# A change to a kernel

A Trainium2 kernel in raw Bass. Each change is traced through the code before it is run; then its result is given, and at the end why.

## The inputs

From the reference program:

~~~python
kernel_name = 'mk_adj_resnorm_d2_adj_256_1b742d'
_drawn_inputs = setup_inputs
def setup_inputs(seed: int = 0):
    np.random.seed(seed)
    _w = jnp.asarray
    def _rec_inputs():
        import jax
        import jax.numpy as jnp
        _gk = jax.random.key(seed)
        x = -0.0005207 + 1.001 * jax.random.normal(jax.random.fold_in(_gk, 1), (8192, 256), jnp.float32)
        _a = jax.random.bernoulli(jax.random.fold_in(_gk, 2), 0.00390625, (8192, 8192))
        _af = _a.astype(jnp.float32)
        _af = _af * jax.random.uniform(jax.random.fold_in(_gk, 3), (8192, 8192), jnp.float32, 0.05, 0.999999)
        adj = _af
        return x, adj
    x, adj = _rec_inputs()
    def _L0_gnn_setup():
        import jax, jax.numpy as jnp
        import numpy as np
        N = 8192
        D = 256
        DENSITY = 0.02
        key = jax.random.key(seed)
        k1, k2, k3, k4 = jax.random.split(key, 4)
        inputs = jax.random.normal(k1, (N, D), dtype=jnp.float32)
        vals = jax.random.uniform(k2, (N, N), dtype=jnp.float32, minval=0.1, maxval=1.0)
        mask = jax.random.uniform(k3, (N, N), dtype=jnp.float32) < DENSITY
        adj = jnp.where(mask, vals, 0.0)
        H_v = 0.1 * jax.random.normal(k4, (D, 1), dtype=jnp.float32)
        return {'inputs': inputs, 'adj': adj, 'H_v': H_v}
    _L0_gnn_all = _L0_gnn_setup()
    _L0_gnn_in = {k: v for k, v in _L0_gnn_all.items() if k in ('H_v', )}
    del _L0_gnn_all
    def _L1_gnn_setup():
        import jax, jax.numpy as jnp
        import numpy as np
        N = 8192
        D_IN = 256
        D_OUT = 256
        key = jax.random.key(seed)
        k1, k2, k3 = jax.random.split(key, 3)
        x = jax.random.normal(k1, (N, D_IN), dtype=jnp.float32)
        adj = jax.random.uniform(k2, (N, N), dtype=jnp.float32)
        W = jax.random.normal(k3, (D_OUT, D_IN), dtype=jnp.float32) * (1.0 / np.sqrt(D_IN))
        return {'x': x, 'adj': adj, 'W': W}
    _L1_gnn_all = _L1_gnn_setup()
    _L1_gnn_in = {k: v for k, v in _L1_gnn_all.items() if k in ('W', )}
    del _L1_gnn_all
    return {
        "x": x,
        "adj": adj,
        "L0_gnn_H_v": _L0_gnn_in["H_v"],
        "L1_gnn_W": _L1_gnn_in["W"],
    }
def setup_inputs(seed=0):
    import zlib
    import numpy as np
    out = dict(_drawn_inputs(seed))
    spreads = {}
    factors = {}
    for name, (base, spread) in spreads.items():
        noise = np.random.default_rng([zlib.crc32(name.encode()), seed]).standard_normal(out[name].shape)
        drawn = base * np.exp(spread * noise) if base else spread * noise
        out[name] = jnp.asarray(drawn.astype(out[name].dtype))
    for name, factor in factors.items():
        out[name] = (out[name] * factor).astype(out[name].dtype)
    return out
~~~

## The kernel

This version passes the check below. Parts that the changes do not touch are left out, as marked.

~~~python
from contextlib import ExitStack
import math
import concourse.bass as bass
from concourse import mybir
ALU = mybir.AluOpType
ACT = mybir.ActivationFunctionType
F32 = mybir.dt.float32
F16 = mybir.dt.float16
BF16 = mybir.dt.bfloat16
I32 = mybir.dt.int32
AX_X = mybir.AxisListType.X
P = 128
N = 8192
D = 256
NB = N // P
GROUP = 1024
TILES = GROUP // P
STEPS = N // GROUP
LOAD = 2048
LOADS = N // LOAD
SLOTS = 3
RING = 4
QUARTERS = 4
QUARTER = NB // QUARTERS
# ... lines 25 to 30 stand in the diff
    return SLOTS * r + off
def ahead(off, t, k, steps):
    more, k = divmod(k + steps, STEPS)
    return off + more, does(t, more), k
def does(t, lag):
    return t is None or 0 <= t + lag < NB
def graph_network(nc, x, adj, h_v, w, out):
    scores_row = nc.dram_tensor("scores_row", (NB, P), F32).ap()
    y_rows = nc.dram_tensor("y_rows", (N, ROW), F32).ap()
    x1_rows = nc.dram_tensor("x1_rows", (N, ROW), F32).ap()
    with ExitStack() as ctx:
        ident = ctx.enter_context(nc.sbuf_tensor("ident", [P, P], F32))
        least_sum = ctx.enter_context(nc.sbuf_tensor("least_sum", [P, 1], F32))
        attention_layer(nc, x, adj, h_v, scores_row, y_rows, ident, least_sum)
        convolution_layer(nc, adj, w, y_rows, x1_rows, out, ident, least_sum)
def attention_layer(nc, x, adj, h_v, scores_row, y_rows, ident, least_sum):
# ... lines 47 to 50 left out
    with ExitStack() as ctx:
        def sb(name, shape, dt):
            return ctx.enter_context(nc.sbuf_tensor(name, shape, dt))
        def sem(name):
            return ctx.enter_context(nc.semaphore(name))
        x_parts = sb("x_parts", [P, NB, 2, D], F16)
        scores = sb("scores", [P, N], F32)
# ... lines 58 to 82 left out
        ones = early[0:1, 3 * D:3 * D + P]
        squares = sb("squares", [P, QUARTERS], F32)
        top = sb("top", [P, 1], F32)
        small = sb("small", [1, 8], F32)
        gains = sb("gains", [P, 2], F32)
        turned = [ctx.enter_context(nc.psum_tensor(f"turned{i}", [P, GROUP], F32)) for i in range(2)]
        acc = [ctx.enter_context(nc.psum_tensor(f"acc{i}", [P, 2 * D], F32)) for i in range(SLOTS)]
        scores_turned, top_turned, spread = acc[1], acc[2][:, 0:P], acc[2][:, P:P + 2]
# ... lines 91 to 98 left out
        scores_in = [sem(f"scores_in{i}") for i in range(LOADS)]
        squared = sem("squared")
        topped = sem("topped")
        top_turn = sem("top_turn")
        bound_ready = sem("bound_ready")
        rooted = sem("rooted_bound")
        chain = sem("prepare_chain")
        gain_pair = sem("gain_pair")
        gain_spread = sem("gain_spread")
        gains_ready = sem("gains_ready")
        x_high = sem("x_high")
        x_low = sem("x_low")
        loaded = [sem(f"loaded{i}") for i in range(SLOTS * LOADS)]
# ... lines 112 to 136 left out
        PAIRS = STEPS // 2
        HIGH_BY_ACT = [k for k in range(1, STEPS, 2) if k not in HIGH_BY_DVE]
        LOW_BY_POOL = [k for k in range(1, STEPS, 2) if k not in LOW_BY_DVE]
        def periods(eng, period):
            for t in (-3, -2, -1, 0):
                period(0, t, t)
            with eng.Fori(0, 20) as r:
                for off in (1, 2, 3):
                    period(r, off, None)
            for t in (61, 62, 63, 64):
                period(0, t, t)
        def static_below(r, g, n):
            return isinstance(r, int) and g < n
        def await_dma_turned(eng, r, off, k):
            eng.wait_ge(dma_turned[k % RING], 32 * (2 * value(r, off) + k // RING + 1))
        def low_place(off, k):
            return logits[:, off % SLOTS, k * GROUP:k * GROUP + GROUP // 2].bitcast(F16)
        def await_part(eng, by_dve, dve_steps, by_other, other_steps, r, off, k):
# ... lines 155 to 171 left out
            def load(r, off, c):
                sp.dma_start(logits[:, off % SLOTS, c * LOAD:(c + 1) * LOAD],
                             adj[bass.ds(value(r, off) * P, P), c * LOAD:(c + 1) * LOAD]
                             ).then_inc(loaded[(off % SLOTS) * LOADS + c], 16)
# ... lines 176 to 241 left out
            def period(r, off, t):
                for k in range(STEPS):
                    o, there, _ = ahead(off, t, k, SCALE_AHEAD)
                    if there:
                        part = logits[:, o % SLOTS, k * GROUP:(k + 1) * GROUP]
                        if t == -2 and k % 2 == 0:
                            pool.wait_ge(scores_in[k // 2], 16)
                        pool.wait_ge(marked, STEPS * value(r, o) + k + 1)
                        pool.wait_ge(adj_summed, STEPS * value(r, o) + k + 1)
                        pool.tensor_tensor(part, part, scores[:, k * GROUP:(k + 1) * GROUP],
                                           ALU.mult).then_inc(scaled, 1)
                    o, there, kk = ahead(off, t, k, PARTS_AHEAD)
                    if there and kk in LOW_BY_POOL:
                        subtract_high(pool, r, o, kk).then_inc(low_by_pool, 1)
# ... lines 256 to 294 left out
            def period(r, off, t):
                for k in range(STEPS):
                    o, there, kk = ahead(off, t, k, MARK_AHEAD)
                    if there:
                        sum_adj(r, o, kk)
                    if t == -2 and k % 2 == 1:
                        x_high_part(k // 2)
                    o, there, kk = ahead(off, t, k, PE_AHEAD)
                    if there and kk % 2 == 0:
                        high_from_psum(r, o, kk)
                    o, there, kk = ahead(off, t, k, PARTS_AHEAD)
                    if there and kk in HIGH_BY_ACT:
                        to, of = make_high(act, r, o, kk)
                        act.activation(to, of, ACT.Copy).then_inc(high_by_act, 1)
                    o, there, kk = ahead(off, t, k, EXP_AHEAD)
                    if there:
                        exponentiate(r, o, kk)
            periods(act, period)
        @block.vector
        def _(dve):
# ... lines 315 to 355 left out
            def mark(r, off, k):
# ... lines 357 to 361 left out
                dve.tensor_scalar(absent[:, k % 2, :], logits[:, u, k * GROUP:(k + 1) * GROUP],
                                  0.0, MASKED, ALU.is_equal, ALU.mult).then_inc(marked, 1)
            def mask(r, off, k):
                u, g = off % SLOTS, STEPS * value(r, off) + k
                part = logits[:, u, k * GROUP:(k + 1) * GROUP]
# ... lines 367 to 372 left out
            def finish_max(r, off):
# ... lines 374 to 382 left out
                dve.tensor_scalar(exp_bias[:, u:u + 1], row_max[:, u:u + 1], -1.0, EXP_SHIFT,
                                  ALU.mult, ALU.add).then_inc(bias_ready, 1)
            def low_from_psum(r, off, k):
                dve.wait_ge(hi_ready, PAIRS * value(r, off) + k // 2 + 1)
                dve.tensor_tensor(wT_lo[:, k % RING, :], turned[k // 2 % 2][:, :],
                                  wT_hi[:, k % RING, :], ALU.subtract).then_inc(lo_ready, 1)
            def finish_block(r, off):
                u, b = off % SLOTS, value(r, off)
                def follows(ins, n):
                    ins.then_inc(tail, 1)
                    dve.wait_ge(tail, TAIL_STEPS * b + n)
# ... lines 394 to 415 left out
                dve.sem_inc(slots_free, 1)
            def period(r, off, t):
# ... lines 418 to 441 left out
        def _(pe):
            pe.wait_ge(ident_ready, 1)
            pe.wait_ge(scored, NB)
            pe.transpose(scores_turned[0:NB, 0:P], score_cols, ident[:, :]
                         ).then_inc(scores_turn, 1)
            pe.wait_ge(topped, 1)
            pe.transpose(top_turned[0:1, :], top[:, 0:1], ident[:, :]).then_inc(top_turn, 1)
            pe.wait_ge(gain_pair, 1)
            pe.matmul(spread, ones, small[:, 6:8], start=True, stop=True
                      ).then_inc(gain_spread, 1)
            def turn(r, off, k):
# ... lines 453 to 456 left out
                for i in range(TILES):
                    at = k * GROUP + i * P
                    mm = pe.transpose(turned[k // 2 % 2][:, i * P:(i + 1) * P],
                                      logits[:, off % SLOTS, at:at + P], ident[:, :])
                mm.then_inc(pe_turned, 1)
            def period(r, off, t):
                if does(t, 0):
# ... lines 464 to 466 left out
                for k in range(STEPS):
# ... lines 468 to 470 left out
                    if not does(t, 0):
                        continue
                    if k % 2 == 0:
                        pe.wait_ge(lo_ready, PAIRS * value(r, off) + k // 2 + 1)
                    else:
                        await_dma_turned(pe, r, off, k)
                    for i in range(TILES):
                        j = k * TILES + i
                        tile = slice(i * P, (i + 1) * P)
                        pe.matmul(acc[off % SLOTS][:, :], wT_hi[:, k % RING, tile],
                                  x_parts[:, j, :, :].rearrange("p a d -> p (a d)"),
                                  start=(j == 0), stop=(j == NB - 1), skip_group_check=True)
                        mm = pe.matmul(acc[off % SLOTS][:, D:2 * D], wT_lo[:, k % RING, tile],
                                       x_parts[:, j, 0, :], start=False, stop=(j == NB - 1),
                                       skip_group_check=True)
                    mm.then_inc(multiplied, 1)
# ... lines 487 to 497 stand in the diff
        def sem(name):
            return ctx.enter_context(nc.semaphore(name))
        w_in = sb("w_in", [P, 2, D], F32)
        w_square = sb("w_square", [P, 2, D], F32)
        w_norms = sb("w_norms", [P, 2], F32)
        extremes = sb("extremes", [P, 2], F32)
        small = sb("small1", [1, 8], F32)
# ... lines 505 to 520 stand in the diff
        chain = sem("gain_chain")
        extremes_ready = sem("extremes_ready")
        extremes_turn = sem("extremes_turn")
        bound_squared = sem("bound_squared")
        bound_ready = sem("bound_ready")
        gain_pair = sem("gain_pair1")
# ... lines 527 to 595 stand in the diff
            def follows(ins):
                links[0] += 1
# ... lines 598 to 696 stand in the diff
    PARTS_AHEAD, DMA_AHEAD, PE_AHEAD = 4, 3, 2
    with ExitStack() as ctx:
        def sb(name, shape, dt):
# ... lines 700 to 710 stand in the diff
        x1 = sb("x1_again", [P, SLOTS, ROW], F32)
        own = sb("own", [P, D], F32)
        carrier = sb("carrier1", [P, 1], F32)
        total_lo = sb("total_lo", [P, D], F32)
        total = sb("total", [P, D], F32)
# ... lines 716 to 720 left out
        root = sb("root1", [P, 1], F32)
        rstd = sb("rstd1", [P, 1], F32)
        result = sb("result", [P, SLOTS, D], F32)
        turned = [ctx.enter_context(nc.psum_tensor(f"a_turned{i}", [P, 2 * GROUP], F16)) for i in range(2)]
        acc = [ctx.enter_context(nc.psum_tensor(f"a_acc{i}", [P, 2 * D], F32)) for i in range(SLOTS)]
        loaded = [sem(f"a_loaded{i}") for i in range(SLOTS * LOADS)]
        x1_loaded = [sem(f"x1_loaded{i}") for i in range(SLOTS)]
        ident16_ready = sem("ident16_ready")
        topped = sem("a_topped")
# ... lines 730 to 740 left out
        rooted = sem("a_rooted")
        tail = sem("a_tail")
        slots_free = sem("a_slots_free")
        carried = sem("carried")
        stored = sem("stored")
        result_free = sem("result_free")
# ... lines 747 to 753 stand in the diff
                    period(r, off, None)
            for t in (61, 62, 63, 64):
                period(0, t, t)
        def transposed_by(eng, r, off, k):
            if k in BY_PE:
                eng.wait_ge(pe_turned, len(BY_PE) * value(r, off) + PE_ORDER.index(k) + 1)
            else:
                same = [j for j in BY_DMA if j % RING == k % RING]
                eng.wait_ge(dma_turned[k % RING],
                            16 * (len(same) * value(r, off) + same.index(k) + 1))
        block = ctx.enter_context(nc.Block())
        @block.sync
        def _(sp):
            sp.sem_inc(result_free, SLOTS)
            def load(r, off, c):
                sp.dma_start(rows[:, off % SLOTS, c * LOAD:(c + 1) * LOAD],
                             adj[bass.ds(value(r, off) * P, P), c * LOAD:(c + 1) * LOAD]
                             ).then_inc(loaded[(off % SLOTS) * LOADS + c], 16)
            def turn(r, off, k):
                g = STEPS * value(r, off) + k
                sp.wait_ge(lo_ready, g + 1)
                sp.sem_inc(carried, 1)
                if not (isinstance(r, int) and g < RING):
                    sp.wait_ge(multiplied, g - RING + 1)
                    sp.sem_inc(carried, 1)
                sp.dma_start_transpose(
                    aT[:, k % RING, :, :].rearrange("p a (t i) -> p (a t) i", i=P),
# ... lines 781 to 791 stand in the diff
                                 ).then_inc(x1_loaded[off % SLOTS], 16)
                for k in range(STEPS):
# ... lines 794 to 799 stand in the diff
                    if k == 5 and does(t, -1):
                        b = value(r, off - 1)
                        sp.wait_ge(tail, TAIL_STEPS * b + TAIL_STEPS)
                        sp.dma_start(out[bass.ds(b * P, P), :], result[:, (off - 1) % SLOTS, :]
                                     ).then_inc(stored, 16)
                if does(t, -1):
                    sp.wait_ge(stored, 16 * value(r, off))
                    sp.sem_inc(result_free, 1)
            periods(sp, period)
        @block.scalar
        def _(act):
            def high_part(r, off, k):
# ... lines 812 to 814 left out
                if not (isinstance(r, int) and g < RING):
                    transposed_by(act, r, off + (k - RING) // STEPS, (k - RING) % STEPS)
                act.activation(parts[:, k % RING, 0, :], rows[:, u, k * GROUP:(k + 1) * GROUP],
                               ACT.Copy, scale=scale[:, u:u + 1]).then_inc(hi_ready, 1)
            def evacuate(r, off, k):
# ... lines 820 to 822 left out
                if not (isinstance(r, int) and g < RING):
                    act.wait_ge(multiplied, g - RING + 1)
                act.activation(aT[:, k % RING, :, :].rearrange("p a j -> p (a j)"),
                               turned[BY_PE[k]][:, :], ACT.Copy).then_inc(evacuated, 1)
            def period(r, off, t):
                for k in range(STEPS):
                    o, there, kk = ahead(off, t, k, PARTS_AHEAD)
                    if there:
                        high_part(r, o, kk)
                    o, there, kk = ahead(off, t, k, PE_AHEAD)
                    if there and kk in BY_PE:
                        evacuate(r, o, kk)
                    if does(t, -1) and k == 3:
                        u, b = (off - 1) % SLOTS, value(r, off - 1)
                        act.wait_ge(totalled, b + 1)
                        act.wait_ge(x1_loaded[u], 16 * (r + (off - 1) // SLOTS + 1))
                        act.activation(message[:, u, :], total[:, :], ACT.Relu,
                                       scale=x1[:, u, D + 1:D + 2]).then_inc(message_ready, 1)
                    if does(t, -1) and k == 4:
                        act.wait_ge(varied, value(r, off - 1) + 1)
                        act.activation(root[:, :], mean_var[:, 1:2], ACT.Sqrt,
                                       bias=eps[:, 0:1]).then_inc(rooted, 1)
            periods(act, period)
        @block.vector
        def _(dve):
            dve.sem_inc(slots_free, SLOTS)
            dve.tensor_copy(ident16[:, :], ident[:, :]).then_inc(ident16_ready, 1)
            dve.memset(eps[:, :], EPS)
# ... lines 851 to 857 stand in the diff
                u, b = off % SLOTS, value(r, off)
# ... lines 859 to 865 stand in the diff
                follows(dve.tensor_scalar(top[:, u, 1:2].bitcast(I32), top[:, u, 0:1].bitcast(I32),
                                          0x7F800000, None, ALU.bitwise_and), 3)
                follows(dve.reciprocal(top[:, u, 2:3], top[:, u, 1:2]), 4)
                dve.tensor_scalar(inv_scale[:, u:u + 1], top[:, u, 1:2], 1.0 / X_TOP, None, ALU.mult)
                dve.tensor_scalar(scale[:, u:u + 1], top[:, u, 2:3], X_TOP, None,
                                  ALU.mult).then_inc(scale_ready, 1)
            def low_part(r, off, k):
# ... lines 873 to 875 left out
                dve.scalar_tensor_tensor(out=parts[:, k % RING, 1, :],
                                         in0=rows[:, u, k * GROUP:(k + 1) * GROUP],
                                         scalar=scale[:, u:u + 1], in1=parts[:, k % RING, 0, :],
                                         op0=ALU.mult, op1=ALU.subtract).then_inc(lo_ready, 1)
            def add_parts(r, off):
                u, b = off % SLOTS, value(r, off)
                hi = support[:, bass.ds(b, 1), 0, :].rearrange("p a d -> p (a d)")
                lo = support[:, bass.ds(b, 1), 1, :].rearrange("p a d -> p (a d)")
                dve.tensor_tensor(own[:, :], hi, lo, ALU.add).then_inc(tail, 1)
                dve.wait_ge(multiplied, STEPS * b + STEPS)
                dve.wait_ge(tail, TAIL_STEPS * b + 1)
                dve.scalar_tensor_tensor(out=total_lo[:, :], in0=acc[u][:, D:2 * D],
                                         scalar=inv_scale[:, u:u + 1], in1=own[:, :],
                                         op0=ALU.mult, op1=ALU.add).then_inc(tail, 1)
                dve.wait_ge(tail, TAIL_STEPS * b + 2)
                dve.scalar_tensor_tensor(out=total[:, :], in0=acc[u][:, 0:D],
                                         scalar=inv_scale[:, u:u + 1], in1=total_lo[:, :],
                                         op0=ALU.mult, op1=ALU.add).then_inc(totalled, 1)
            def add_residual(r, off):
                u, b = off % SLOTS, value(r, off)
                dve.wait_ge(message_ready, b + 1)
                dve.tensor_tensor(y[:, :], message[:, u, :], x1[:, u, 0:D],
                                  ALU.add).then_inc(tail, 1)
# ... lines 899 to 903 left out
            def normalise(r, off):
                u, b = off % SLOTS, value(r, off)
                dve.wait_ge(rooted, b + 1)
                dve.reciprocal(rstd[:, :], root[:, :]).then_inc(tail, 1)
                dve.wait_ge(tail, TAIL_STEPS * b + 5)
                dve.wait_ge(result_free, b + 1)
                dve.tensor_scalar(result[:, u, :], y[:, :], mean_var[:, 0:1], rstd[:, 0:1],
# ... lines 911 to 921 stand in the diff
                            add_parts(r, off - 1)
                        if k == 3:
# ... lines 924 to 930 stand in the diff
        def _(pe):
            pe.wait_ge(ident16_ready, 1)
            def turn(r, off, k):
                m = len(BY_PE) * value(r, off) + PE_ORDER.index(k)
                since = next(n for n in range(1, len(BY_PE) + 1)
                             if BY_PE[PE_ORDER[(PE_ORDER.index(k) - n) % len(BY_PE)]] == BY_PE[k])
                pe.wait_ge(lo_ready, STEPS * value(r, off) + k + 1)
                if not (isinstance(r, int) and m < since):
                    pe.wait_ge(evacuated, m - since + 1)
                for i in range(2 * TILES):
                    a, at = i // TILES, i % TILES * P
                    mm = pe.transpose(turned[BY_PE[k]][:, i * P:(i + 1) * P],
                                      parts[:, k % RING, a, at:at + P], ident16[:, :])
                mm.then_inc(pe_turned, 1)
# ... lines 945 to 949 left out
            def period(r, off, t):
                if does(t, 0):
                    pe.wait_ge(slots_free, value(r, off) + 1)
                for k in range(STEPS):
                    o, there, kk = ahead(off, t, k, PE_AHEAD)
                    if there and kk in BY_PE:
                        turn(r, o, kk)
                    if not does(t, 0):
                        continue
                    turned_by(r, off, k)
                    for i in range(TILES):
                        j = k * TILES + i
                        tile = slice(i * P, (i + 1) * P)
                        pe.matmul(acc[off % SLOTS][:, :], aT[:, k % RING, 0, tile],
                                  support[:, j, :, :].rearrange("p a d -> p (a d)"),
                                  start=(j == 0), stop=(j == NB - 1), skip_group_check=True)
                        mm = pe.matmul(acc[off % SLOTS][:, D:2 * D], aT[:, k % RING, 1, tile],
                                       support[:, j, 0, :], start=False, stop=(j == NB - 1),
                                       skip_group_check=True)
                    mm.then_inc(multiplied, 1)
# ... lines 970 to 985 left out
~~~

## The check

Each version is built for the chip and then run in the instruction-level simulator with its race detector on. The run must end, and the outputs must be finite and agree with the reference within bounds. A version can fail by a data race, a semaphore race, a deadlock, NaN or inf, wrong values, a read of memory that it has not written, or a refusal by the build. The simulator fills memory that was never written with NaN and refuses most reads of bytes that still belong to an earlier tile. The race detector takes semaphore waits and drains, with what follows from them, as order. Queue order serves between TensorE's matmuls and transposes, except in the row-tile case below; on another engine it does not order a compute instruction's write after an earlier compute instruction's read, whatever the distance. It also counts as data races, when nothing orders them, two engines on one PSUM bank and 32-partition quadrant, reads included; two matmuls from different row tiles of one tiling mode into one bank and quadrant; and two Pool instructions in which different Q7 cores both read or both write the same 16 partitions, the cores being counted from each operand's start partition. A wait on an engine's compute instruction covers its earlier compute instructions. Most reads of SBUF or PSUM bytes last written under another tensor's name are refused, padding included.

## Change 1, to the kernel above

~~~diff
--- before.py
+++ after.py
@@ -25,6 +25,7 @@
 EPS = 1e-5
 MASKED = -(2.0 ** 100)
 EXP_SHIFT = 15.0 * math.log(2.0)
+EARLY = 2
 X_TOP = 2.0 ** 14
 ROW = D + 4
 def value(r, off):
@@ -487,11 +488,20 @@
             periods(pe, period)
 def convolution_layer(nc, adj, w, y_rows, x1_rows, out, ident, least_sum):
     with ExitStack() as ctx:
-        support = ctx.enter_context(nc.sbuf_tensor("support", [P, NB, 2, D], F16))
-        prepare_support(nc, w, y_rows, x1_rows, ident, least_sum, support)
-        aggregate(nc, adj, x1_rows, out, ident, support)
-def prepare_support(nc, w, y_rows, x1_rows, ident, least_sum, support):
+        def sb(name, shape, dt):
+            return ctx.enter_context(nc.sbuf_tensor(name, shape, dt))
+        support = sb("support", [P, NB, 2, D], F16)
+        rows = sb("rows", [P, SLOTS, N], F32)
+        step_top = sb("step_top", [P, SLOTS, STEPS], F32)
+        prepare_support(nc, adj, w, y_rows, x1_rows, ident, least_sum, support, rows, step_top)
+        aggregate(nc, adj, x1_rows, out, ident, support, rows, step_top)
+def prepare_support(nc, adj, w, y_rows, x1_rows, ident, least_sum, support, rows, step_top):
     BUFS = 4
+    PAIR = 2
+    PAIRS = NB // PAIR
+    LOOPS = 5
+    LAST = 3 + LOOPS * BUFS
+    LATE = LOOPS * GROUP
     with ExitStack() as ctx:
         def sb(name, shape, dt):
             return ctx.enter_context(nc.sbuf_tensor(name, shape, dt))
@@ -505,16 +515,18 @@
         ones = sb("ones1", [1, P], F32)
         gains = sb("gains1", [P, 2], F32)
         wT = sb("wT", [P, 2, D], F32)
-        y = sb("y_again", [P, BUFS, ROW], F32)
-        root = sb("root", [P, BUFS, 2], F32)
-        dinv = sb("dinv", [P, BUFS, 2], F32)
-        x1 = sb("x1", [P, BUFS, ROW], F32)
-        x1T = sb("x1T", [P, BUFS, D], F32)
+        y = sb("y_again", [P, BUFS, PAIR, ROW], F32)
+        root = sb("root", [P, BUFS, PAIR, 2], F32)
+        dinv = sb("dinv", [P, BUFS, PAIR, 2], F32)
+        x1 = sb("x1", [P, BUFS, PAIR, ROW], F32)
+        x1T = sb("x1T", [P, BUFS, PAIR * D], F32)
         w_turned = ctx.enter_context(nc.psum_tensor("w_turned", [P, 2 * D], F32))
         extremes_turned = ctx.enter_context(nc.psum_tensor("extremes_turned", [P, 512], F32))
         spread = ctx.enter_context(nc.psum_tensor("spread1", [P, 512], F32))
-        turned = [ctx.enter_context(nc.psum_tensor(f"x1_turned{i}", [P, 512], F32)) for i in range(2)]
-        product = [ctx.enter_context(nc.psum_tensor(f"product{i}", [P, 512], F32)) for i in range(2)]
+        turned = [ctx.enter_context(nc.psum_tensor(f"x1_turned{i}", [P, PAIR * D], F32))
+                  for i in range(2)]
+        product = [ctx.enter_context(nc.psum_tensor(f"product{i}", [P, PAIR * D], F32))
+                   for i in range(2)]
         w_loaded = sem("w_loaded")
         w_turn = sem("w_turn")
         w_ready = sem("w_ready")
@@ -527,69 +539,93 @@
         gain_spread = sem("gain_spread1")
         gains_ready = sem("gains_ready")
         loaded = [sem(f"y_loaded{i}") for i in range(BUFS)]
+        fetched = [sem(f"fetched{i}") for i in range(EARLY)]
         rooted = sem("rooted")
         inverted = sem("inverted")
         x1_ready = sem("x1_ready")
+        factors_ready = sem("factors_ready")
         x1_stored = [sem(f"x1_stored{i}") for i in range(BUFS)]
         turn_done = sem("turn_done")
         x1T_ready = sem("x1T_ready")
         product_done = sem("product_done")
         support_hi = sem("support_hi")
         support_lo = sem("support_lo")
-        def periods(eng, period):
+        def periods(eng, period, before={}):
             for t in (-2, -1, 0, 1, 2):
+                if t in before:
+                    before[t]()
                 period(0, t, t)
-            with eng.Fori(0, 13) as r:
+            with eng.Fori(0, LOOPS) as r:
                 for off in (3, 4, 5, 6):
                     period(r, off, None)
-            for t in range(55, NB):
+            for t in range(LAST, PAIRS):
                 period(0, t, t)
+        def has(t, lag):
+            return t is None or 0 <= t + lag < PAIRS
+        def pair_of(dram, m):
+            return dram[bass.ds(m * PAIR * P, PAIR * P), :].rearrange("(a p) d -> p a d", p=P)
+        def support_part(m, a, part):
+            return support[:, bass.ds(m * PAIR + a, 1), part, :].rearrange("p a d -> p (a d)")
         block = ctx.enter_context(nc.Block())
         @block.sync
         def _(sp):
             sp.dma_start(w_in[:, :, :], w.rearrange("(a p) d -> p a d", p=P)).then_inc(w_loaded, 16)
             def load(r, off):
-                b = BUFS * r + off
-                sp.dma_start(y[:, off % BUFS, :], y_rows[bass.ds(b * P, P), :]
+                sp.dma_start(y[:, off % BUFS, :, :], pair_of(y_rows, BUFS * r + off)
                              ).then_inc(loaded[off % BUFS], 16)
             def period(r, off, t):
+                m = BUFS * r + off
                 if t == -2:
                     for b in range(BUFS):
                         load(0, b)
-                if does(t, 2):
-                    b = BUFS * r + off + 2
-                    sp.wait_ge(x1_ready, b + 1)
-                    if does(t, 2 + BUFS):
+                if has(t, 2):
+                    u = (off + 2) % BUFS
+                    sp.wait_ge(x1_ready, m + 3)
+                    if has(t, 2 + BUFS):
                         load(r, off + 2 + BUFS)
-                    sp.dma_start(x1_rows[bass.ds(b * P, P), :], x1[:, (off + 2) % BUFS, :]
-                                 ).then_inc(x1_stored[(off + 2) % BUFS], 16)
+                    sp.wait_ge(factors_ready, m + 3)
+                    sp.dma_start(pair_of(x1_rows, m + 2), x1[:, u, :, :]
+                                 ).then_inc(x1_stored[u], 16)
+                if t is None and off - 3 < EARLY:
+                    i = off - 3
+                    sp.dma_start(rows[:, i, bass.ds(r * GROUP, GROUP)],
+                                 adj[i * P:(i + 1) * P, bass.ds(r * GROUP, GROUP)]
+                                 ).then_inc(fetched[i], 16)
+                if t in (LAST, LAST + 3):
+                    i = (t - LAST) // 3
+                    sp.dma_start(rows[:, i, LATE:], adj[i * P:(i + 1) * P, LATE:]
+                                 ).then_inc(fetched[i], 16)
             periods(sp, period)
             for i in range(BUFS):
-                sp.wait_ge(x1_stored[i], 16 * (NB // BUFS))
+                sp.wait_ge(x1_stored[i], 16 * (PAIRS // BUFS))
         @block.scalar
         def _(act):
-            act.wait_ge(bound_squared, 1)
-            act.activation(small[:, 3:4], small[:, 2:3], ACT.Sqrt).then_inc(bound_ready, 1)
-            def period(r, off, t):
-                b = BUFS * r + off
-                if does(t, 2):
+            def root_of_bound():
+                act.wait_ge(bound_squared, 1)
+                act.activation(small[:, 3:4], small[:, 2:3], ACT.Sqrt).then_inc(bound_ready, 1)
+            def period(r, off, t):
+                m = BUFS * r + off
+                if has(t, 2):
                     u = (off + 2) % BUFS
                     act.wait_ge(loaded[u], 16 * (r + (off + 2) // BUFS + 1))
                     if t is None or t + 2 >= BUFS:
-                        act.wait_ge(inverted, b + 2 - BUFS + 1)
-                    act.activation(root[:, u, :], y[:, u, D:D + 2], ACT.Sqrt).then_inc(rooted, 1)
-                if does(t, 1):
-                    act.wait_ge(turn_done, b + 2)
+                        act.wait_ge(inverted, m + 2 - BUFS + 1)
+                    act.activation(root[:, u, :, :], y[:, u, :, D:D + 2], ACT.Sqrt
+                                   ).then_inc(rooted, 1)
+                if has(t, 1):
+                    act.wait_ge(turn_done, m + 2)
                     if t is None or t + 1 >= BUFS:
-                        act.wait_ge(product_done, b + 1 - BUFS + 1)
-                    act.activation(x1T[:, (off + 1) % BUFS, :], turned[(off + 1) % 2][:, 0:D],
+                        act.wait_ge(product_done, m + 1 - BUFS + 1)
+                    act.activation(x1T[:, (off + 1) % BUFS, :], turned[(off + 1) % 2][:, :],
                                    ACT.Copy).then_inc(x1T_ready, 1)
-                if does(t, 0):
-                    act.wait_ge(product_done, b + 1)
-                    act.activation(support[:, bass.ds(b, 1), 0, :].rearrange("p a d -> p (a d)"),
-                                   product[off % 2][:, 0:D], ACT.Copy,
-                                   scale=x1[:, off % BUFS, D:D + 1]).then_inc(support_hi, 1)
-            periods(act, period)
+                if has(t, 0):
+                    act.wait_ge(product_done, m + 1)
+                    act.wait_ge(factors_ready, m + 1)
+                    for a in range(PAIR):
+                        act.activation(support_part(m, a, 0), product[off % 2][:, a * D:(a + 1) * D],
+                                       ACT.Copy, scale=x1[:, off % BUFS, a, D:D + 1]
+                                       ).then_inc(support_hi, 1)
+            periods(act, period, {0: root_of_bound})
         @block.vector
         def _(dve):
             links = [0]
@@ -598,99 +634,130 @@
                 ins.then_inc(chain, 1)
                 dve.wait_ge(chain, links[0])
             dve.memset(ones[:, :], 1.0)
+            dve.memset(x1[:, :, :, D + 2:], 0.0)
             dve.tensor_scalar(extremes[:, 1:2], least_sum[:, :], 1.0, None, ALU.add).then_inc(chain, 1)
             links[0] += 1
             dve.wait_ge(w_loaded, 16)
-            for m in range(2):
-                ins = dve.tensor_tensor_reduce(w_square[:, m, :], w_in[:, m, :], w_in[:, m, :],
-                                               1.0, 0.0, ALU.mult, ALU.add, w_norms[:, m:m + 1])
+            for i in range(2):
+                ins = dve.tensor_tensor_reduce(w_square[:, i, :], w_in[:, i, :], w_in[:, i, :],
+                                               1.0, 0.0, ALU.mult, ALU.add, w_norms[:, i:i + 1])
             follows(ins)
             follows(dve.reciprocal(extremes[:, 1:2], extremes[:, 1:2]))
             dve.tensor_reduce(extremes[:, 0:1], w_norms[:, :], AX_X, ALU.max
                               ).then_inc(extremes_ready, 1)
-            dve.wait_ge(w_turn, 1)
-            dve.tensor_copy(wT[:, :, :].rearrange("p a d -> p (a d)"), w_turned[:, :]
-                            ).then_inc(w_ready, 1)
-            dve.wait_ge(extremes_turn, 1)
-            follows(dve.tensor_reduce(small[:, 0:2], extremes_turned[0:1, 0:2 * P].rearrange(
-                "a (b p) -> a b p", b=2), AX_X, ALU.max))
-            follows(dve.tensor_tensor(small[:, 2:3], small[:, 0:1], small[:, 1:2], ALU.mult))
-            follows(dve.tensor_scalar(small[:, 2:3], small[:, 2:3], float(D), 2.0 ** -100,
-                                      ALU.mult, ALU.max))
-            dve.sem_inc(bound_squared, 1)
-            dve.wait_ge(bound_ready, 1)
-            follows(dve.tensor_scalar(small[:, 4:5].bitcast(I32), small[:, 3:4].bitcast(I32),
-                                      0x7F800000, None, ALU.bitwise_and))
-            follows(dve.reciprocal(small[:, 5:6], small[:, 4:5]))
-            dve.tensor_scalar(small[:, 7:8], small[:, 4:5], 1.0 / X_TOP, None, ALU.mult)
-            dve.tensor_scalar(small[:, 6:7], small[:, 5:6], X_TOP, None, ALU.mult
-                              ).then_inc(gain_pair, 1)
-            dve.wait_ge(gain_spread, 1)
-            dve.tensor_copy(gains[:, :], spread[:, 0:2]).then_inc(gains_ready, 1)
-            dve.wait_ge(gains_ready, 1)
-            def period(r, off, t):
-                b = BUFS * r + off
-                if does(t, 2):
+            def take_w():
+                dve.wait_ge(w_turn, 1)
+                dve.tensor_copy(wT[:, :, :].rearrange("p a d -> p (a d)"), w_turned[:, :]
+                                ).then_inc(w_ready, 1)
+            def find_gain():
+                dve.wait_ge(extremes_turn, 1)
+                follows(dve.tensor_reduce(small[:, 0:2], extremes_turned[0:1, 0:2 * P].rearrange(
+                    "a (b p) -> a b p", b=2), AX_X, ALU.max))
+                follows(dve.tensor_tensor(small[:, 2:3], small[:, 0:1], small[:, 1:2], ALU.mult))
+                follows(dve.tensor_scalar(small[:, 2:3], small[:, 2:3], float(D), 2.0 ** -100,
+                                          ALU.mult, ALU.max))
+                dve.sem_inc(bound_squared, 1)
+                dve.wait_ge(bound_ready, 1)
+                follows(dve.tensor_scalar(small[:, 4:5].bitcast(I32), small[:, 3:4].bitcast(I32),
+                                          0x7F800000, None, ALU.bitwise_and))
+                follows(dve.reciprocal(small[:, 5:6], small[:, 4:5]))
+                dve.tensor_scalar(small[:, 7:8], small[:, 4:5], 1.0 / X_TOP, None, ALU.mult)
+                dve.tensor_scalar(small[:, 6:7], small[:, 5:6], X_TOP, None, ALU.mult
+                                  ).then_inc(gain_pair, 1)
+                dve.wait_ge(gain_spread, 1)
+                dve.tensor_copy(gains[:, :], spread[:, 0:2]).then_inc(gains_ready, 1)
+                dve.wait_ge(gains_ready, 1)
+                for m in range(2):
+                    make_factors(m)
+            def make_factors(u):
+                dve.tensor_scalar(x1[:, u, :, D:D + 1], dinv[:, u, :, 0:1], gains[:, 0:1], None,
+                                  ALU.mult)
+                dve.tensor_scalar(x1[:, u, :, D + 1:D + 2], dinv[:, u, :, 0:1], gains[:, 1:2], None,
+                                  ALU.mult).then_inc(factors_ready, 1)
+            def period(r, off, t):
+                m = BUFS * r + off
+                if has(t, 2):
                     u = (off + 2) % BUFS
-                    dve.wait_ge(rooted, b + 3)
+                    dve.wait_ge(rooted, m + 3)
                     if t is None or t + 2 >= BUFS:
                         dve.wait_ge(x1_stored[u], 16 * (r + (off + 2) // BUFS))
-                        dve.wait_ge(turn_done, b + 2 - BUFS + 1)
-                        dve.wait_ge(support_hi, b + 2 - BUFS + 1)
-                    dve.reciprocal(dinv[:, u, :], root[:, u, :]).then_inc(inverted, 1)
-                    dve.wait_ge(inverted, b + 3)
-                    dve.tensor_scalar(x1[:, u, D:D + 2], gains[:, :], dinv[:, u, 0:1], None,
-                                      ALU.mult)
-                    dve.tensor_copy(x1[:, u, D + 2:D + 4], y[:, u, D + 2:D + 4])
-                    dve.tensor_scalar(x1[:, u, 0:D], y[:, u, 0:D], y[:, u, D + 2:D + 3],
-                                      dinv[:, u, 1:2], ALU.subtract, ALU.mult
-                                      ).then_inc(x1_ready, 1)
-                if does(t, 0):
-                    dve.wait_ge(support_hi, b + 1)
-                    hi = support[:, bass.ds(b, 1), 0, :].rearrange("p a d -> p (a d)")
-                    lo = support[:, bass.ds(b, 1), 1, :].rearrange("p a d -> p (a d)")
-                    dve.scalar_tensor_tensor(out=lo, in0=product[off % 2][:, 0:D],
-                                             scalar=x1[:, off % BUFS, D:D + 1], in1=hi,
-                                             op0=ALU.mult, op1=ALU.subtract).then_inc(support_lo, 1)
-            periods(dve, period)
+                        dve.wait_ge(turn_done, m + 2 - BUFS + 1)
+                        dve.wait_ge(support_hi, PAIR * (m + 2 - BUFS + 1))
+                    dve.reciprocal(dinv[:, u, :, :], root[:, u, :, :]).then_inc(inverted, 1)
+                    dve.wait_ge(inverted, m + 3)
+                    for a in range(PAIR):
+                        ins = dve.tensor_scalar(x1[:, u, a, 0:D], y[:, u, a, 0:D],
+                                                y[:, u, a, D + 2:D + 3], dinv[:, u, a, 1:2],
+                                                ALU.subtract, ALU.mult)
+                    ins.then_inc(x1_ready, 1)
+                    if t is None or t >= 0:
+                        make_factors(u)
+                if t == -2:
+                    take_w()
+                if has(t, 0):
+                    for a in range(PAIR):
+                        dve.wait_ge(support_hi, PAIR * m + a + 1)
+                        ins = dve.scalar_tensor_tensor(
+                            out=support_part(m, a, 1), in0=product[off % 2][:, a * D:(a + 1) * D],
+                            scalar=x1[:, off % BUFS, a, D:D + 1], in1=support_part(m, a, 0),
+                            op0=ALU.mult, op1=ALU.subtract)
+                    ins.then_inc(support_lo, 1)
+                if t is None and 0 <= off - 6 + EARLY - 1 < EARLY:
+                    i = off - 6 + EARLY - 1
+                    dve.wait_ge(fetched[i], 16 * (r + 1))
+                    dve.tensor_reduce(step_top[:, i, bass.ds(r, 1)],
+                                      rows[:, i, bass.ds(r * GROUP, GROUP)],
+                                      AX_X, ALU.max, apply_absolute_value=True)
+            periods(dve, period, {0: find_gain})
+            for i in range(EARLY):
+                dve.wait_ge(fetched[i], 16 * (LOOPS + 1))
+                dve.tensor_reduce(step_top[:, i, LOOPS:], rows[:, i, LATE:].rearrange(
+                    "p (k j) -> p k j", j=GROUP), AX_X, ALU.max, apply_absolute_value=True)
         @block.tensor
         def _(pe):
             pe.wait_ge(w_loaded, 16)
             for k in range(2):
-                for m in range(2):
-                    mm = pe.transpose(w_turned[:, k * D + m * P:k * D + (m + 1) * P],
-                                      w_in[:, m, k * P:(k + 1) * P], ident[:, :])
+                for i in range(2):
+                    mm = pe.transpose(w_turned[:, k * D + i * P:k * D + (i + 1) * P],
+                                      w_in[:, i, k * P:(k + 1) * P], ident[:, :])
             mm.then_inc(w_turn, 1)
-            pe.wait_ge(extremes_ready, 1)
-            for i in range(2):
-                mm = pe.transpose(extremes_turned[0:1, i * P:(i + 1) * P], extremes[:, i:i + 1],
-                                  ident[:, :])
-            mm.then_inc(extremes_turn, 1)
-            pe.wait_ge(gain_pair, 1)
-            pe.matmul(spread[:, 0:2], ones[:, :], small[:, 6:8], start=True, stop=True
-                      ).then_inc(gain_spread, 1)
-            pe.wait_ge(w_ready, 1)
-            def period(r, off, t):
-                b = BUFS * r + off
-                if does(t, 1):
-                    pe.wait_ge(x1_ready, b + 2)
+            def turn_extremes():
+                pe.wait_ge(extremes_ready, 1)
+                for i in range(2):
+                    mm = pe.transpose(extremes_turned[0:1, i * P:(i + 1) * P], extremes[:, i:i + 1],
+                                      ident[:, :])
+                mm.then_inc(extremes_turn, 1)
+                pe.wait_ge(w_ready, 1)
+            def spread_gains():
+                pe.wait_ge(gain_pair, 1)
+                pe.matmul(spread[:, 0:2], ones[:, :], small[:, 6:8], start=True, stop=True
+                          ).then_inc(gain_spread, 1)
+            def period(r, off, t):
+                m = BUFS * r + off
+                if has(t, 1):
+                    pe.wait_ge(x1_ready, m + 2)
                     if t is None or t + 1 >= 2:
-                        pe.wait_ge(x1T_ready, b + 1 - 2 + 1)
-                    for k in range(2):
-                        mm = pe.transpose(turned[(off + 1) % 2][:, k * P:(k + 1) * P],
-                                          x1[:, (off + 1) % BUFS, k * P:(k + 1) * P], ident[:, :])
+                        pe.wait_ge(x1T_ready, m)
+                    for a in range(PAIR):
+                        for k in range(2):
+                            at = a * D + k * P
+                            mm = pe.transpose(turned[(off + 1) % 2][:, at:at + P],
+                                              x1[:, (off + 1) % BUFS, a, k * P:(k + 1) * P],
+                                              ident[:, :])
                     mm.then_inc(turn_done, 1)
-                if does(t, 0):
-                    pe.wait_ge(x1T_ready, b + 1)
+                if has(t, 0):
+                    pe.wait_ge(x1T_ready, m + 1)
                     if t is None or t >= 2:
-                        pe.wait_ge(support_lo, b - 2 + 1)
-                    for k in range(2):
-                        mm = pe.matmul(product[off % 2][:, 0:D],
-                                       x1T[:, off % BUFS, k * P:(k + 1) * P], wT[:, k, :],
-                                       start=(k == 0), stop=(k == 1))
+                        pe.wait_ge(support_lo, m - 2 + 1)
+                    for a in range(PAIR):
+                        for k in range(2):
+                            at = a * D + k * P
+                            mm = pe.matmul(product[off % 2][:, a * D:(a + 1) * D],
+                                           x1T[:, off % BUFS, at:at + P], wT[:, k, :],
+                                           start=(k == 0), stop=(k == 1))
                     mm.then_inc(product_done, 1)
-            periods(pe, period)
-def aggregate(nc, adj, x1_rows, out, ident, support):
+            periods(pe, period, {0: turn_extremes, 1: spread_gains})
+def aggregate(nc, adj, x1_rows, out, ident, support, rows, step_top):
     BY_PE = {2: 0, 4: 1, 7: 0}
     PE_ORDER = sorted(BY_PE)
     BY_DMA = [k for k in range(STEPS) if k not in BY_PE]
@@ -700,11 +767,9 @@
             return ctx.enter_context(nc.sbuf_tensor(name, shape, dt))
         def sem(name):
             return ctx.enter_context(nc.semaphore(name))
-        rows = sb("rows", [P, SLOTS, N], F32)
         parts = sb("parts", [P, RING, 2, GROUP], F16)
         aT = sb("aT", [P, RING, 2, GROUP], F16)
         ident16 = sb("ident16", [P, P], F16)
-        step_top = sb("step_top", [P, SLOTS, STEPS], F32)
         top = sb("row_top", [P, SLOTS, 3], F32)
         scale = sb("scale", [P, SLOTS], F32)
         inv_scale = sb("inv_scale", [P, SLOTS], F32)
@@ -747,7 +812,7 @@
         TAIL_STEPS = 6
         SCALING_STEPS = 4
         def periods(eng, period):
-            for t in (-2, -1, 0):
+            for t in (-1, 0):
                 period(0, t, t)
             with eng.Fori(0, 20) as r:
                 for off in (1, 2, 3):
@@ -781,11 +846,6 @@
                     parts[:, k % RING, :, :].rearrange("p a j -> p (a j)")
                 ).then_inc(dma_turned[k % RING], 16)
             def period(r, off, t):
-                if t == -2:
-                    for b in range(SLOTS):
-                        for c in range(LOADS):
-                            load(0, b, c)
-                    return
                 if does(t, 0):
                     sp.wait_ge(slots_free, value(r, off) + 1)
                     sp.dma_start(x1[:, off % SLOTS, :], x1_rows[bass.ds(value(r, off) * P, P), :]
@@ -794,6 +854,9 @@
                     o, there, kk = ahead(off, t, k, DMA_AHEAD)
                     if there and kk in BY_DMA:
                         turn(r, o, kk)
+                    if t == -1 and k >= STEPS - LOADS:
+                        for b in range(EARLY, SLOTS):
+                            load(0, b, k - (STEPS - LOADS))
                     if k % 2 == 1 and does(t, 0) and does(t, SLOTS):
                         sp.wait_ge(lo_ready, STEPS * value(r, off) + k + 1)
                         load(r, off + SLOTS, k // 2)
@@ -851,7 +914,8 @@
             def find_top(r, off, k):
                 u = off % SLOTS
                 if k % 2 == 0:
-                    dve.wait_ge(loaded[u * LOADS + k // 2], 16 * (r + off // SLOTS + 1))
+                    dve.wait_ge(loaded[u * LOADS + k // 2],
+                                16 * (r + off // SLOTS + (0 if u < EARLY else 1)))
                 dve.tensor_reduce(step_top[:, u, k:k + 1], rows[:, u, k * GROUP:(k + 1) * GROUP],
                                   AX_X, ALU.max, apply_absolute_value=True).then_inc(topped, 1)
             def find_scale(r, off):
@@ -859,7 +923,8 @@
                 def follows(ins, n):
                     ins.then_inc(scaling, 1)
                     dve.wait_ge(scaling, SCALING_STEPS * b + n)
-                dve.wait_ge(topped, STEPS * b + STEPS)
+                if not (isinstance(r, int) and b < EARLY):
+                    dve.wait_ge(topped, STEPS * (b - EARLY + 1))
                 follows(dve.tensor_reduce(top[:, u, 0:1], step_top[:, u, :], AX_X, ALU.max), 1)
                 follows(dve.tensor_scalar(top[:, u, 0:1], top[:, u, 0:1], 2.0 ** -100, None,
                                           ALU.max), 2)
@@ -911,11 +976,14 @@
                                   ALU.subtract, ALU.mult).then_inc(tail, 1)
                 dve.sem_inc(slots_free, 1)
             def period(r, off, t):
+                if t == -1:
+                    for b in range(EARLY):
+                        find_scale(0, b)
                 for k in range(STEPS):
                     o, there, kk = ahead(off, t, k, PARTS_AHEAD)
                     if there:
                         low_part(r, o, kk)
-                    if does(t, 2):
+                    if does(t, 2) and t != -1:
                         find_top(r, off + 2, k)
                     if does(t, -1):
                         if k == 2:
@@ -924,7 +992,7 @@
                             add_residual(r, off - 1)
                         if k == 4:
                             normalise(r, off - 1)
-                if does(t, 2):
+                if does(t, 2) and t != -1:
                     find_scale(r, off + 2)
             periods(dve, period)
         @block.tensor
~~~

### Trace

1. The hunks in order.
- `EARLY = 2` is added.
- `rows` and `step_top` move up to `convolution_layer`; `PAIR=2`, `PAIRS=32`, `LOOPS=5`, `LAST=23`, `LATE=5120`.
- `y`, `root`, `dinv`, `x1`, `x1T` gain a pair dimension; `turned[i]` and `product[i]` are `[P, 512]` fp32, one bank each, both halves now used.
- New semaphores `fetched[0..1]` and `factors_ready`; `periods` gains `before`; SP loads and stores pairs and fetches two `adj` blocks into `rows`; ACT defers the bound's square root and writes `support` once per `a`.
- DVE: memset of `x1[..., D+2:]`, then `take_w`, `find_gain`, `make_factors`, per-`a` low parts, early `step_top` reductions. PE: `turn_extremes` before t=0, `spread_gains` before t=1.
- `aggregate`: signature, removed allocations, period -2 dropped, slot 2 loaded at t=-1, new `loaded` and `topped` counts, `find_scale(0, 0..1)` at t=-1.

2. Loop cover. Static m=-2..2, loop m=4r+3..4r+6 for r=0..4 gives 3..22, static 23..31. All 32 pairs are met once. `x1_stored[i]` ends at 16·8=128, which equals `16 * (PAIRS // BUFS)`.

3. Space and legality. SBUF per partition during `prepare_support`: `support` 65536, `rows` 98304, `y` and `x1` 8320 each, `x1T` 8192, three weight tiles 6144, small tiles under 2 KiB: about 192 KiB, below the about 208 KiB usable with the default DMA scratch. PSUM: `w_turned`, `extremes_turned`, `spread`, two `turned`, two `product` make 7 banks of 8. Each new `tensor_scalar` has fp32 pointer scalars in SBUF. `scalar_tensor_tensor` has one PSUM input. Nothing printed points to a refusal.

4. Does the deferred gain chain deadlock?
- DVE t=-2 needs `rooted>=1` (ACT t=-2 after `loaded[0]>=16`), raises `x1_ready` to 1, then `take_w` gives `w_ready`.
- DVE t=-1 needs `rooted>=2`. ACT t=-1 gives it before `act.wait_ge(turn_done, m + 2)` = 1, which PE t=-1 meets from `x1_ready>=1`.
- PE `turn_extremes` needs `extremes_ready` and `w_ready`, both already raised. DVE `find_gain` raises `bound_squared`, and ACT `root_of_bound` before t=0 answers, so `gain_pair` rises.
- PE t=0 needs `x1_ready>=2` and `x1T_ready>=1`, both from t=-1. It does not wait on the gains, so it reaches `spread_gains`.
- DVE then runs `make_factors(0)` and `(1)`: `factors_ready`=2.
- SP at t=-2 holds on `factors_ready>=1`, with pairs 0..3 loaded already and pair 4 issued just before. ACT t=0 needs `loaded[2]`, `turn_done>=2`, `product_done>=1`, `factors_ready>=1`.

Every wait is reachable.

5. `factors_ready` counts. Pair p brings it to p+1 (pair 2 at t=0 gives 3). SP waits m+3 for pair m+2, and ACT waits m+1 for pair m. The memset of `x1[..., D+2:]` is an earlier DVE instruction, so that wait covers it and the 260-column store reads written bytes only. `dinv` is read after `dve.wait_ge(inverted, m + 3)`, and `gains` after `gains_ready`.

6. Matmuls into `product`. The second `start=True` group (a=1) clears the bank's bits after group a=0 has finished. The Trainium skill, PSUM — Partial Sum Buffer, states that such a matmul clears bits and not data, and that harm comes to a group still open. Group a=0 is closed, so its columns 0..255 keep their values.

7. Readers of `product[off % 2]`. Lines:
- ACT: `for a in range(PAIR): act.activation(support_part(m, a, 0), product[off % 2][:, a * D:(a + 1) * D], ...).then_inc(support_hi, 1)`.
- DVE: `dve.wait_ge(support_hi, PAIR * m + a + 1)`, then `in0=product[off % 2][:, a * D:(a + 1) * D]`.

At t=0, m=0: ACT instruction a=0 reads columns 0..255 and brings `support_hi` to 1. ACT instruction a=1 reads columns 256..511 and brings it to 2. DVE a=0 waits for `support_hi>=1` only, then reads columns 0..255 of `product[0]`.

Is the DVE a=0 read ordered against the ACT a=1 read? `product[0]` is 512 fp32 = 2 KiB per partition, one bank, and both reads span all 128 partitions, so all four quadrants. In one direction, DVE has seen count 1, which is ACT a=0; a wait covers earlier instructions of that engine, and a=1 is later. The DVE waits before it at t=0 are `rooted>=3` (ACT t=0, first block, earlier than both reads) and `inverted>=3`. In the other direction, ACT a=1 carries no wait of its own; the waits before it are `product_done>=1` and `factors_ready>=1`, neither of which follows the DVE read. The Trainium skill, PSUM — Partial Sum Buffer, states that two engines on one bank and quadrant collide, read against read and at disjoint columns too, and the check counts the same. Before the change ACT read once per bank, and `support_hi>=b+1` covered it. The pair is unordered at m=0 and again at every m: at m=10 DVE waits 21 while ACT a=1 gives 22; at m=31, 63 against 64. This is a data race that holds on every schedule.

8. DVE a=1 waits `2m+2`, which covers both ACT reads. The PE rewrite of the bank waits `support_lo>=m-1`, raised by DVE a=1 of pair m-2, so it follows all four reads. `turned` is read by ACT alone, under `turn_done` and `x1T_ready>=m`.

9. `fetched[i]`. In the loop SP issues chunk r of block i with `.then_inc(fetched[i], 16)` at off=3+i; DVE waits `16 * (r + 1)` at off=5+i. Is chunk r+1 held back until that wait? For i=0, SP at m=7 (r=1) first waits `x1_ready>=10`, raised at DVE m=7, after the DVE wait at m=5. For i=1: SP m=8, DVE wait at m=6. The late fetches at t=23 and 26 follow DVE m=21 and 22 in the same way, and they bring each count to 96=`16 * (LOOPS + 1)`. One DMA is in flight per semaphore. Columns 0..5119 and 5120..8191 cover `rows`, and `step_top` 0..4 and 5..7 are all written.

10. `aggregate`. `find_top` starts at t=0 for block 2: u=2, wait 16·(0+0+1)=16, met by the loads at t=-1 (k=4..7, c=0..3). Block 3 (off=3, r=0, u=0) waits 16·(0+1+0)=16, the first load on that semaphore. Block 5 (u=2) waits 32. Block 63 waits 16·21=336, and slot 0 takes blocks 3..63, which is 21 loads. `topped` for b=2 is 8=`STEPS * (b - EARLY + 1)`. `find_scale` runs in block order 0,1,2, so `scaling` agrees. The early `step_top` writes carry no increment; their order before `find_scale(0, 0)` rests on the block boundary, whose mechanics are not printed. The waits of `high_part` and `low_part` are left out.

11. Weighing. The build shows no refusal, and the gain chain completes. The bank overlap of step 7 arises at pair 0 of `prepare_support` and is certain on every schedule. It comes before anything in `aggregate`, where the unprinted boundary and the left-out waits of step 10 stay open. The forecast is a data race: ACT's a=1 read and DVE's a=0 read of `product[0]` on one PSUM bank.

Verdict before the run: it fails with a data race (chance of passing: 6 in 100).

### Result

The version failed with a data race.

~~~text
PsumBankConflict: PSUM bank conflict (core 0): DVE READ(product0) and the earlier Activation READ(product0) both use PSUM bank 5, partitions 0-31, and nothing orders them: the earlier instruction is Activation instruction #1489 and engine DVE is only synchronized with Activation instructions through #1488.
Prior Instruction I-4065 : ACT Activation out=[dt.float16@support_set+512:[[32768, 128], [1, 256]]] in=[dt.float32@product0_set+256:[[512, 128], [1, 256]], 0, dt.float32@x1_set+516:[[2080, 128], [1, 1]], 0] func=ActivationFunctionType.Copy  update:S[support_hi]++1
Current Instruction I-4355 : DVE TensorScalarPtr wait:S[support_hi]>=1 out=[dt.float16@support_set+256:[[32768, 128], [1, 256]]] in=[dt.float32@product0_set:[[512, 128], [1, 256]], dt.float32@x1_set+256:[[2080, 128], [1, 1]], dt.float16@support_set:[[32768, 128], [1, 256]]] op0=AluOpType.mult reverse0=False op1=AluOpType.subtract reverse1=False apply_transpose=False is_tensor_scalar_addr=False is_scalar_tensor_tensor=True is_tensor_tensor_scan=False negate_second_output=False 
~~~

## Trying a fix

Step 7 already found this: DVE's `support_hi>=1` covers Activation through #1488, while #1489 is the `a=1` read at `product0_set+256` in bank 5. DVE must wait for `PAIR * (m + 1)` before its first read; reordering Activation would cost more.

~~~diff
--- before.py
+++ after.py
@@ -696,6 +696,6 @@
                     take_w()
                 if has(t, 0):
+                    dve.wait_ge(support_hi, PAIR * (m + 1))
                     for a in range(PAIR):
-                        dve.wait_ge(support_hi, PAIR * m + a + 1)
                         ins = dve.scalar_tensor_tensor(
                             out=support_part(m, a, 1), in0=product[off % 2][:, a * D:(a + 1) * D],
~~~

Count 2m+2 comes from ACT's second read, so both ACT reads precede both DVE reads; PE's later rewrite still waits for `support_lo`. ACT's second read needs nothing from DVE in that period, so no cycle forms. Space is unchanged. The remaining risk is a hidden fault in `aggregate`, whose left-out waits and block boundary carry the early `step_top` and `rows` data. Passing is likely. Chance of passing: 85 in 100.

The patched version passed the check.

The pass confirms step 7: both DVE reads now wait for both ACT reads of the bank, which cures the fault (not run on a chip). It gives up only the overlap of DVE's first read with ACT's second, the very access at fault; pairing and early fetches stay. That reordering Activation "would cost more" was not tested. The pass also leaves no further fault showing in `aggregate`.

## Why change 1 failed

The deciding rule is that order between engines on PSUM goes by bank and 32-partition quadrant, reads and disjoint columns included. It comes from the message and from the Trainium skill, PSUM — Partial Sum Buffer. Before the change ACT read each product once, so `support_hi` at `b + 1` covered its whole use of the bank.

A run on a chip could go wrong too: that page reports `PSUM_COLLISION`, status 1004 and wrong reads when such accesses overlap, likely here because DVE is released as ACT's second read begins (not run).

The trace in hindsight. Step 7 decided it, and its counts hold: 1 against 2 at m=0, 21 against 22 at m=10, 63 against 64 at m=31.

Step 10 left open the block boundary before `find_scale(0, 0)` and the left-out waits of `high_part` and `low_part`. The patched version changes none of these and passes the check, so that doubt is settled for the simulator. The same pass bears out the deadlock reading of step 4 and the fetch order of step 9. The trace named no second fault, and none appeared.

To carry over. When a change packs two results into one PSUM bank, check that every access by one engine is ordered, one way or the other, against every access by another engine to the same bank and 32-partition quadrant, reads and disjoint columns included. A wait that covers only the matching columns is not enough.
